# A change to a kernel

A Trainium2 kernel in raw Bass. Each change is traced through the code before it is run; then its result is given, and at the end why.

## The inputs

From the reference program:

~~~python
kernel_name = 'mk_cond_seq_d1_seqx_r4_0b3fc7'
_drawn_inputs = setup_inputs
def setup_inputs(seed: int=0):
    np.random.seed(seed)
    _w = jnp.asarray
    def _rec_inputs():
        import jax
        import jax.numpy as jnp
        _rk = jax.random.key(seed)
        x = -0.0003929 + 0.9999 * jax.random.normal(jax.random.fold_in(_rk, 1), (128, 64, 256), jnp.float32)
        _lenS = 64 - jax.random.randint(jax.random.fold_in(_rk, 7), (128,), 0, max(1, 64 // 4) + 1, jnp.int32)
        _lenS2 = 64 - jax.random.randint(jax.random.fold_in(_rk, 8), (128,), 0, max(1, 64 // 4) + 1, jnp.int32)
        cond_256 = -0.0209273 + 1.04763 * jax.random.normal(jax.random.fold_in(_rk, 11), (128, 64), jnp.float32)
        return (x, cond_256)
    x, cond_256 = _rec_inputs()
    def _L0_cond_setup():
        import jax, jax.numpy as jnp
        import numpy as np
        EPS = 1e-06
        def act_quant(x):
            scale = 127.0 / jnp.clip(jnp.max(jnp.abs(x), axis=-1, keepdims=True), 1e-05, None)
            return jnp.clip(jnp.round(x * scale), -128.0, 127.0) / scale
        def weight_quant(w):
            scale = 1.0 / jnp.clip(jnp.mean(jnp.abs(w)), 1e-05, None)
            return jnp.clip(jnp.round(w * scale), -1.0, 1.0) / scale
        key = jax.random.key(seed)
        k0, k1, k2, k3, k4 = jax.random.split(key, 5)
        B, S, D, FF, C = (4, 1024, 256, 1024, 64)
        return {'x': jax.random.normal(k0, (B, S, D), jnp.float32), 'cond': jax.random.normal(k1, (B, C), jnp.float32), 'norm_w': jax.random.normal(k2, (D, C), jnp.float32) * 0.02, 'up_w': jax.random.normal(k3, (2 * FF, D), jnp.float32) * 0.02, 'down_w': jax.random.normal(k4, (D, FF), jnp.float32) * 0.02}
    _L0_cond_all = _L0_cond_setup()
    _L0_cond_in = {k: v for k, v in _L0_cond_all.items() if k in ('norm_w', 'up_w', 'down_w')}
    del _L0_cond_all
    return {'x': x, 'cond_256': cond_256, 'L0_cond_norm_w': _L0_cond_in['norm_w'], 'L0_cond_up_w': _L0_cond_in['up_w'], 'L0_cond_down_w': _L0_cond_in['down_w']}
def setup_inputs(seed=0):
    import zlib
    import numpy as np
    out = dict(_drawn_inputs(seed))
    spreads = {}
    factors = {'cond_256': 8.0, 'L0_cond_norm_w': 8.0}
    for name, (base, spread) in spreads.items():
        noise = np.random.default_rng([zlib.crc32(name.encode()), seed]).standard_normal(out[name].shape)
        drawn = base * np.exp(spread * noise) if base else spread * noise
        out[name] = jnp.asarray(drawn.astype(out[name].dtype))
    for name, factor in factors.items():
        out[name] = (out[name] * factor).astype(out[name].dtype)
    return out
~~~

## The kernel

This version passes the check below. Parts that the changes do not touch are left out, as marked.

~~~python
import concourse.bass as bass
from concourse import mybir
from contextlib import ExitStack
def cond_bitlinear_ffn(nc: bass.Bass, x, cond_norm, up_wT, down_wT, out):
    fp32, fp16, bf16 = mybir.dt.float32, mybir.dt.float16, mybir.dt.bfloat16
    int16, int32 = mybir.dt.int16, mybir.dt.int32
    ALU, ACT, AX = mybir.AluOpType, mybir.ActivationFunctionType, mybir.AxisListType
    P = 128
    B, S, D = x.shape
    C = cond_norm.shape[0]
    FF = down_wT.shape[0]
    KD = D // P
    NF = FF // P
    NG = 4
    TOK = NG * P
    NT = B * S // TOK
    G = NT * NG
    BT = TOK // S
    SP_B = P // BT
    CW = 512
    NJ = FF // CW
    VAL, GATE = 0, 1
    AHEAD = 2
    F32G = 2
    XS, HS, QS, US, HA = 6, 3, 6, 3, 4
    DEQ = 16
    EPS = 1e-6
    QMIN = 1e-5
    TINY = 1e-30
    TOP = 2.0 ** 10
    EXP_BITS = 0x7F800000
    x_tiles = x.rearrange("b s d -> (b s) d").rearrange("(t p n) d -> t p (n d)", p=P, n=NG)
    out_tiles = out.rearrange("b s d -> (b s) d").rearrange("(t p n) d -> t p (n d)", p=P, n=NG)
    def quantised(g):
        return max(0, min(G, g - (2 if g < 12 else 1 if g < 20 else 0)))
    def downed(g):
        behind = 5 if g < 16 else 4 if g < 24 else 3 if g < G else 0
        return max(0, min(G, g - behind))
    def hcount(g):
        return g + 1 - F32G
    scale_dram = nc.dram_tensor("scale_dram", [B, D], fp32).ap()
    ctx = ExitStack()
    with ctx:
        def sb(name, shape, dt):
            return ctx.enter_context(nc.sbuf_tensor(name, shape, dt))
        def pb(name, shape, dt=fp32):
            return ctx.enter_context(nc.psum_tensor(name, shape, dt))
        def sem(name):
            return ctx.enter_context(nc.semaphore(name))
        ident = sb("ident", [P, P], fp32)
# ... lines 51 to 55 left out
        cn_sb = sb("cn_sb", [C, B + D], fp32)
        cond_sb, norm_sb = cn_sb[:, 0:B], cn_sb[:, B:B + D]
        scaleT = sb("scaleT", [P, KD, BT], fp32)
        hT32 = sb("hT32", [P, F32G, KD, P], fp32)
        cond_rep = sb("cond_rep", [C, BT, SP_B], fp32)
        scale_nat = sb("scale_nat", [P, D], fp32)
        scale_tok = sb("scale_tok", [P, 2, D], fp32)
        maxima = sb("maxima", [P, 1 + 2 * NJ], fp32)
        top = sb("top", [4, NJ], fp32)
        top_low = sb("top_low", [4, NJ], fp32)
        top_pow = sb("top_pow", [4, NJ], fp32)
        top_diag = sb("top_diag", [4, NJ, 4], fp32)
        power = sb("power", [P, 1 + 2 * NJ], fp32)
        recip = sb("recip", [P, 1 + 2 * NJ], fp32)
        comp = sb("comp", [P, NJ, 2], fp32)
        w_in = sb("w_in", [P, NJ, 2, KD, CW], fp32)
        w_hi = sb("w_hi", [P, NJ, 2, KD, CW], fp16)
        w_lo = sb("w_lo", [P, NJ, 2, KD, CW], fp16)
        dw = sb("dw", [P, NF, D], fp32)
        dw_abs = sb("dw_abs", [P, NF, D], bf16)
        dw_int = sb("dw_int", [P, NF, D], int16)
        dw_q = sb("dw_q", [P, NF, D], bf16)
        dsum = sb("dsum", [P, 1], fp32)
# ... lines 79 to 81 left out
        x_sb = sb("x_sb", [P, XS, NG, D], fp32)
# ... lines 83 to 85 left out
        rms = sb("rms", [P, 2, NG], fp32)
        rms_s = sb("rms_s", [P, 2, NG], fp32)
# ... lines 88 to 102 left out
        ps_gate = [pb(f"ps_gate{i}", [P, CW]) for i in range(US)]
        ps_val = [pb(f"ps_val{i}", [P, CW]) for i in range(US)]
        ps_y = [pb(f"ps_y{i}", [P, CW]) for i in range(2)]
        ps_awake, ps_scaleT, ps_rep = ps_gate[2], ps_val[2], ps_val[2]
        ps_xT, ps_nat, ps_chain = ps_y[0], ps_y[1], ps_y[1]
        cond_loaded = sem("cond_loaded")
        w_loaded = [[sem(f"w_loaded{j}{s}") for s in range(2)] for j in range(NJ)]
        dw_loaded = sem("dw_loaded")
        x_first = [sem(f"x_first{i}") for i in range(F32G)]
        x_loaded = [sem(f"x_loaded{i}") for i in range(XS)]
        scale_stored = sem("scale_stored")
        scale_loaded = [sem(f"scale_loaded{i}") for i in range(2)]
        hT_loaded = [sem(f"hT_loaded{i}") for i in range(HS)]
        qT_loaded = [sem(f"qT_loaded{i}") for i in range(QS)]
        y_stored = [sem(f"y_stored{i}") for i in range(2)]
        const_ready = sem("const_ready")
        rms_step = sem("rms_step")
        rms_ready = sem("rms_ready")
        lo_ready = sem("lo_ready")
        y_summed = sem("y_summed")
        setup_step = sem("setup_step")
        rep_ready = sem("rep_ready")
        scaleT_ready = sem("scaleT_ready")
        hT32_ready = sem("hT32_ready")
        scale_ready = sem("scale_ready")
        scale0_ready = sem("scale0_ready")
        wmax_ready = sem("wmax_ready")
        top_ready = sem("top_ready")
        recip_ready = sem("recip_ready")
        comp_ready = sem("comp_ready")
        wlo_ready = sem("wlo_ready")
        drec_ready = sem("drec_ready")
        dw_ready = sem("dw_ready")
        rms_s_ready = sem("rms_s_ready")
        hmul_ready = sem("hmul_ready")
        h_ready = sem("h_ready")
# ... lines 139 to 163 left out
        row_ready = sem("row_ready")
        spread_ready = sem("spread_ready")
        dtotal_ready = sem("dtotal_ready")
        gate_ready = sem("gate_ready")
        val_ready = sem("val_ready")
        y_ready = sem("y_ready")
        block = ctx.enter_context(nc.Block())
        @block.sync
        def _(sp):
            def load_w(j, s):
                sp.dma_start(w_in[:, j, s, :, :], up_wT[:, j, s, :, :]).then_inc(w_loaded[j][s], 16)
            def load_x(t):
                if t >= XS:
                    sp.wait_ge(y_summed, NG * (t - XS + 1))
                sp.dma_start(x_sb[:, t % XS, :, :].rearrange("p n d -> p (n d)"), x_tiles[t, :, :])\
                    .then_inc(x_loaded[t % XS], 16)
            def load_scale(t):
                if t == 1:
                    sp.wait_ge(scale_stored, 16)
                if t >= 2:
                    sp.wait_ge(hmul_ready, hcount(NG * (t - 1) - 1))
                rows = scale_dram[BT * t:BT * (t + 1), :].unsqueeze(1).broadcast_to([BT, SP_B, D])
                sp.dma_start(scale_tok[:, t % 2, :], rows).then_inc(scale_loaded[t % 2], 16)
            def turn_h(g):
                i = g - F32G
                sp.wait_ge(lo_ready, hcount(g))
                if i >= HS:
                    sp.wait_ge(val_ready, NJ * (g - HS + 1))
                sp.dma_start_transpose(out=hT[:, i % HS, :, :, :].rearrange("p s k t -> p (s k) t"),
                                       in_=h_hl[:, g % 2, :, :].rearrange("p s d -> p (s d)"))\
                    .then_inc(hT_loaded[i % HS], 16)
            def turn_q(g):
                sp.wait_ge(q_ready, g + 1)
                if g >= QS:
                    sp.wait_ge(y_ready, g - QS + 1)
                sp.dma_start_transpose(out=qT[:, g % QS, :, :], in_=q_bf[:, g % 2, :])\
                    .then_inc(qT_loaded[g % QS], 16)
            def store(t):
                sp.wait_ge(y_summed, NG * (t + 1))
                sp.dma_start(out_tiles[t, :, :], y_out[:, t % 2, :, :].rearrange("p n d -> p (n d)"))\
                    .then_inc(y_stored[t % 2], 16)
            sp.dma_start(cn_sb[:, :], cond_norm).then_inc(cond_loaded, 16)
            load_w(0, GATE)
            load_w(0, VAL)
            sp.dma_start(x_sb[:, 0, F32G:NG, :].rearrange("p n d -> p (n d)"), x_tiles[0, :, F32G * D:NG * D])\
                .then_inc(x_loaded[0], 16)
            load_w(1, GATE)
            load_w(1, VAL)
            load_x(1)
            sp.wait_ge(scale_ready, 1)
            sp.dma_start(scale_dram, scale_nat[:, :]).then_inc(scale_stored, 16)
            turn_h(2)
            load_scale(1)
            turn_h(3)
            sp.dma_start(dw[:, :, :], down_wT.rearrange("(f p) d -> p f d", p=P)).then_inc(dw_loaded, 16)
            load_x(2)
            for g in range(F32G, G + 2):
# ... lines 221 to 244 left out
        def _(pool):
            def rms_of(t, lo=0, hi=NG):
                i = t + 1 if t or lo else 0
                pool.wait_ge(msq_ready, i + 1)
                nc.gpsimd.tensor_tensor(msq_eps[:, t % 2, lo:hi], msq[:, t % 2, lo:hi], eps[:, lo:hi], ALU.add)\
                    .then_inc(rms_step, 1)
                pool.wait_ge(rms_step, i + 1)
                if t >= 2:
                    pool.wait_ge(rms_s_ready, t - 1)
                if t == 2:
                    pool.wait_ge(h_ready, NJ * F32G)
                nc.gpsimd.tensor_tensor(rms[:, t % 2, lo:hi], msq_eps[:, t % 2, lo:hi], half_neg[:, lo:hi], ALU.pow)\
                    .then_inc(rms_ready, 1)
            def low_part(g):
                pool.wait_ge(hi_ready, hcount(g))
                nc.gpsimd.tensor_tensor(h_hl[:, g % 2, 1, :], h[:, g % 2, :], h_hl[:, g % 2, 0, :], ALU.subtract)\
                    .then_inc(lo_ready, 1)
            def sum_y(g):
                t, n = g // NG, g % NG
                if n == 0 and t >= 2:
                    pool.wait_ge(y_stored[t % 2], 16 * (t // 2))
                pool.wait_ge(y_scaled, g + 1)
                nc.gpsimd.tensor_tensor(y_out[:, t % 2, n, :], y_sc[:, g % 2, :], x_sb[:, t % XS, n, :], ALU.add)\
                    .then_inc(y_summed, 1)
            nc.gpsimd.memset(half_neg[:, :], -0.5).then_inc(const_ready, 1)
            nc.gpsimd.memset(eps[:, :], EPS).then_inc(const_ready, 1)
            nc.gpsimd.memset(ident[:, :], 0.0).then_inc(const_ready, 1)
            nc.gpsimd.memset(ones[:, :], 1.0).then_inc(const_ready, 1)
            pool.wait_ge(const_ready, 4)
            nc.gpsimd.affine_select(out=ident[:, :], in_=ident[:, :], compare_op=ALU.not_equal, fill=1.0,
                                    base=0, pattern=[[-1, P]], channel_multiplier=1).then_inc(const_ready, 1)
            nc.gpsimd.memset(tmax_last[:, :], QMIN).then_inc(identb_ready, 1)
            pool.wait_ge(const_ready, 5)
            nc.gpsimd.tensor_copy(ident_bf[:, :], ident[:, :]).then_inc(identb_ready, 1)
            rms_of(0, 0, F32G)
            rms_of(0, F32G, NG)
            low_part(2)
            low_part(3)
            rms_of(1)
            for g in range(F32G, G + 2):
                if g + AHEAD < G:
                    low_part(g + AHEAD)
                for i in range(downed(g - 2), min(downed(g - 1), G - 1)):
                    sum_y(i)
                if g % NG == 1 and g // NG + 1 < NT:
                    rms_of(g // NG + 1)
        @block.scalar
        def _(act):
            def square(t, n):
                if t == 0 and n < F32G:
                    act.wait_ge(x_first[n], 16)
                elif n == 0 or (t == 0 and n == F32G):
                    act.wait_ge(x_loaded[t % XS], 16 * (t // XS + 1))
                if n == 0 and t >= 2:
                    act.wait_ge(rms_ready, t)
                return nc.scalar.activation(squares_out[:, t % 2, n, :], x_sb[:, t % XS, n, :], ACT.Square,
                                            scale=D ** -0.5, accum_out=msq[:, t % 2, n:n + 1])
            def high_part(g):
                i = g - F32G
                act.wait_ge(hmul_ready, hcount(g))
                if i >= 2:
                    act.wait_ge(hT_loaded[(i - 2) % HS], 16 * ((i - 2) // HS + 1))
                nc.scalar.copy(h_hl[:, g % 2, 0, :], h[:, g % 2, :]).then_inc(hi_ready, 1)
            def w_high(j):
                act.wait_ge(recip_ready, 1 + j)
                for s in (GATE, VAL):
                    col = 1 + 2 * j + s
                    nc.scalar.activation(w_hi[:, j, s, :, :], w_in[:, j, s, :, :], ACT.Copy,
                                         scale=recip[:, col:col + 1]).then_inc(whi_ready, 1)
            def gelu(u):
                g, j = u // NJ, u % NJ
                if g < F32G:
                    act.wait_ge(rms_ready, 1)
                    scale = rms[:, 0, g:g + 1]
                else:
                    scale = comp[:, j, GATE:GATE + 1]
                if g == F32G:
                    act.wait_ge(comp_ready, j + 1)
                if u >= US:
                    act.wait_ge(h_ready, u - US + 1)
                act.wait_ge(gate_ready, u + 1)
                nc.scalar.activation(gel[:, u % US, :], ps_gate[u % US][:, :], ACT.Gelu, scale=scale)\
                    .then_inc(gelu_ready, 1)
            def last_take():
                act.wait_ge(last_turned[0], 1)
                nc.scalar.copy(qT[:, (G - 1) % QS, 0:NF // NJ, :].rearrange("p f t -> p (f t)"),
                               ps_gate[2][:, :].bitcast(bf16)[:, 0:CW]).then_inc(last_qT[0], 1)
            def scale_y(g):
                if g >= 2:
                    act.wait_ge(y_summed, g - 1)
                act.wait_ge(deq_ready, g + 1)
                act.wait_ge(y_ready, g + 1)
                nc.scalar.activation(y_sc[:, g % 2, :], ps_y[g % 2][:, 0:D], ACT.Copy,
                                     scale=deq[:, g % DEQ:g % DEQ + 1]).then_inc(y_scaled, 1)
            for n in range(F32G):
                nc.scalar.dma_start(x_sb[:, 0, n, :], x_tiles[0, :, n * D:(n + 1) * D]).then_inc(x_first[n], 16)
            act.wait_ge(const_ready, 1)
            nc.scalar.activation(table[:, :], half_neg[:, 0:1], ACT.Gelu).then_inc(table_ready, 1)
            square(0, 0)
            square(0, 1).then_inc(msq_ready, 1)
            square(0, 2)
            square(0, 3).then_inc(msq_ready, 1)
            gelu(0)
            gelu(1)
            w_high(0)
            high_part(2)
            square(1, 0)
            square(1, 1)
            gelu(2)
            high_part(3)
            square(1, 2)
            square(1, 3).then_inc(msq_ready, 1)
            w_high(1)
            for g in range(F32G, G + 2):
                if g <= G:
                    gelu(NJ * g - 1)
                if g + AHEAD < G:
                    high_part(g + AHEAD)
                for i in range(downed(g - 2), min(downed(g - 1), G - 1)):
# ... lines 364 to 366 left out
                if g == 3:
                    act.wait_ge(dw_loaded, 16)
                    nc.scalar.activation(dw_abs[:, :, :], dw[:, :, :], ACT.Abs, accum_out=dsum[:, :])\
                        .then_inc(dsum_ready, 1)
                if g == 5:
                    act.wait_ge(drec_ready, 1)
                    nc.scalar.activation(dw_int[:, :, :], dw[:, :, :], ACT.Copy, scale=drec[:, 0:1])\
                        .then_inc(dwint_ready, 1)
# ... lines 375 to 383 left out
        def _(dve):
            count = [0]
            def chain(ins):
                count[0] += 1
                ins.then_inc(setup_step, 1)
                dve.wait_ge(setup_step, count[0])
            def power_of_two(i, lo, hi):
                n = hi - lo
                dve.wait_ge(row_ready, i + 1)
                chain(nc.vector.tensor_reduce(top[0:n, i:i + 1], ps_chain[0:n, 0:P], AX.X, ALU.max))
                chain(nc.vector.tensor_scalar(top_low[0:n, i:i + 1], top[0:n, i:i + 1], TINY, 1.0 / TOP, ALU.max, ALU.mult))
                chain(nc.vector.tensor_scalar(top_pow[0:n, i:i + 1].bitcast(int32), top_low[0:n, i:i + 1].bitcast(int32),
                                              EXP_BITS, None, ALU.bitwise_and))
                nc.vector.tensor_scalar(top_diag[0:n, i, 0:n], ident[0:n, 0:n], top_pow[0:n, i:i + 1], None, ALU.mult)\
                    .then_inc(top_ready, 1)
            def take_power(i, lo, hi):
                dve.wait_ge(spread_ready, i + 1)
                nc.vector.reciprocal(recip[:, lo:hi], ps_chain[:, P:P + hi - lo]).then_inc(recip_ready, 1)
                chain(nc.vector.tensor_copy(power[:, lo:hi], ps_chain[:, P:P + hi - lo]))
            def weight_comp(j):
                lo = 1 + 2 * j
                nc.vector.tensor_scalar(comp[:, j, :], power[:, lo:lo + 2], power[:, 0:1], None, ALU.mult)\
                    .then_inc(comp_ready, 1)
            def first_scale():
                dve.wait_ge(scaleT_summed, 1)
                nc.vector.tensor_scalar(scaleT[:, :, :].rearrange("p k b -> p (k b)"), ps_scaleT[:, 0:KD * BT], 1.0, None,
                                        ALU.add).then_inc(scaleT_ready, 1)
                dve.wait_ge(scaleT_ready, 1)
            def take_xT(g):
                dve.wait_ge(xT_turned, g + 1)
                nc.vector.tensor_tensor(hT32[:, g, :, :].rearrange("p k (b s) -> p (k b) s", s=SP_B),
                                        ps_xT[:, 0:D].rearrange("p (c s) -> p c s", s=SP_B),
                                        scaleT[:, :, :].rearrange("p k b -> p (k b)").unsqueeze(2)
                                        .broadcast_to([P, KD * BT, SP_B]), ALU.mult).then_inc(hT32_ready, 1)
            def scale_max():
                dve.wait_ge(nat_summed, 1)
                nc.vector.tensor_scalar(scale_nat[:, :], ps_nat[:, 0:D], 1.0, None, ALU.add).then_inc(scale_ready, 1)
                dve.wait_ge(scale_ready, 1)
                nc.vector.tensor_reduce(maxima[:, 0:1], scale_nat[:, :], AX.X, ALU.max, apply_absolute_value=True)\
                    .then_inc(wmax_ready, 1)
            def scale_first_tile():
                dve.wait_ge(rep_summed, 1)
                nc.vector.tensor_scalar(scale_tok[:, 0, :], ps_rep[:, 0:D], 1.0, None, ALU.add)\
                    .then_inc(scale0_ready, 1)
            def weight_max(j, s):
                col = 1 + 2 * j + s
                dve.wait_ge(w_loaded[j][s], 16)
                nc.vector.tensor_reduce(maxima[:, col:col + 1], w_in[:, j, s, :, :], AX.XY, ALU.max,
                                        apply_absolute_value=True).then_inc(wmax_ready, 1)
            def weight_low(j, s):
                col = 1 + 2 * j + s
                dve.wait_ge(whi_ready, 2 * j + (1 if s == GATE else 2))
                nc.vector.scalar_tensor_tensor(w_lo[:, j, s, :, :], w_in[:, j, s, :, :], recip[:, col:col + 1],
                                               w_hi[:, j, s, :, :], ALU.mult, ALU.subtract).then_inc(wlo_ready, 1)
            def scale_rms(t):
                dve.wait_ge(rms_ready, t + 2)
                nc.vector.tensor_scalar(rms_s[:, t % 2, :], rms[:, t % 2, :], recip[:, 0:1], None, ALU.mult)\
                    .then_inc(rms_s_ready, 1)
            def scale_h(g):
                t, n = g // NG, g % NG
                if n == 0 or g == F32G:
                    dve.wait_ge(rms_s_ready, t + 1)
                    dve.wait_ge(x_loaded[t % XS], 16 * (t // XS + 1))
                    if t == 0:
                        dve.wait_ge(scale0_ready, 1)
                    else:
                        dve.wait_ge(scale_loaded[t % 2], 16 * ((t + 1) // 2 if t % 2 else t // 2))
                if hcount(g) > 2:
                    dve.wait_ge(lo_ready, hcount(g) - 2)
                nc.vector.scalar_tensor_tensor(h[:, g % 2, :], x_sb[:, t % XS, n, :], rms_s[:, t % 2, n:n + 1],
                                               scale_tok[:, t % 2, :], ALU.mult, ALU.mult).then_inc(hmul_ready, 1)
            def combine(u):
                g, j = u // NJ, u % NJ
                if g < F32G:
                    dve.wait_ge(rms_ready, 1)
                    scale = rms[:, 0, g:g + 1]
                else:
                    scale = comp[:, j, VAL:VAL + 1]
                if g == F32G:
                    dve.wait_ge(comp_ready, j + 1)
                dve.wait_ge(gelu_ready, u + 1)
                dve.wait_ge(val_ready, u + 1)
                nc.vector.scalar_tensor_tensor(act_h[:, g % HA, j, :], ps_val[u % US][:, :], scale, gel[:, u % US, :],
                                               ALU.mult, ALU.mult).then_inc(h_ready, 1)
            def token_scale(g):
                i = g % 2
                dve.wait_ge(h_ready, NJ * (g + 1))
                nc.vector.tensor_reduce(tmax[:, i:i + 1], act_h[:, g % HA, :, :], AX.XY, ALU.max,
                                        apply_absolute_value=True).then_inc(tmax_ready, 1)
                dve.wait_ge(tmax_ready, g + 1)
                nc.vector.tensor_scalar(tclip[:, i:i + 1], tmax[:, i:i + 1], QMIN, None, ALU.max)\
                    .then_inc(tclip_ready, 1)
                dve.wait_ge(tclip_ready, g + 1)
                nc.vector.reciprocal(trec[:, i:i + 1], tclip[:, i:i + 1]).then_inc(trec_ready, 1)
            def dequant_scale(g):
                if g >= DEQ:
                    dve.wait_ge(y_scaled, g - DEQ + 1)
                nc.vector.tensor_scalar(deq[:, g % DEQ:g % DEQ + 1], tclip[:, g % 2:g % 2 + 1], dmean127[:, 0:1], None,
                                        ALU.mult).then_inc(deq_ready, 1)
            def quantise(g):
                i = g % 2
                dve.wait_ge(trec_ready, g + 1)
                nc.vector.tensor_scalar(q_int[:, i, :], act_h[:, g % HA, :, :].rearrange("p j c -> p (j c)"),
                                        trec[:, i:i + 1], 127.0, ALU.mult, ALU.mult).then_inc(qint_ready, 1)
                if g >= 2:
                    dve.wait_ge(qT_loaded[(g - 2) % QS], 16 * ((g - 2) // QS + 1))
                dve.wait_ge(qint_ready, g + 1)
                nc.vector.tensor_copy(q_bf[:, i, :], q_int[:, i, :]).then_inc(q_ready, 1)
            def last_part(lo, hi, i):
                u = NJ * G - 1
                dve.wait_ge(gelu_ready, u + 1)
                dve.wait_ge(last_half, i + 1)
                nc.vector.scalar_tensor_tensor(act_h[:, (G - 1) % HA, NJ - 1, lo:hi], ps_val[(u + i) % US][:, 0:hi - lo],
                                               comp[:, NJ - 1, VAL:VAL + 1], gel[:, u % US, lo:hi], ALU.mult, ALU.mult)\
                    .then_inc(last_h, 1)
                dve.wait_ge(last_h, i + 1)
                nc.vector.tensor_reduce(tmax_last[:, 1 + i:2 + i], act_h[:, (G - 1) % HA, NJ - 1, lo:hi], AX.X, ALU.max,
                                        apply_absolute_value=True).then_inc(last_max, 1)
            def last_group():
                g, i = G - 1, (G - 1) % 2
                dve.wait_ge(identb_ready, 1)
                dve.wait_ge(h_ready, NJ * G - 1)
                nc.vector.tensor_reduce(tmax_last[:, 0:1], act_h[:, g % HA, 0, :], AX.X, ALU.max,
                                        apply_absolute_value=True).then_inc(last_max, 1)
                last_part(0, CW // 2, 0)
                last_part(CW // 2, CW, 1)
                dve.wait_ge(last_max, 3)
                nc.vector.tensor_reduce(tclip[:, i:i + 1], tmax_last[:, :], AX.X, ALU.max).then_inc(tclip_ready, 1)
                dve.wait_ge(tclip_ready, g + 1)
                nc.vector.reciprocal(trec[:, i:i + 1], tclip[:, i:i + 1]).then_inc(trec_ready, 1)
                quantise(g)
                dequant_scale(g)
                dve.wait_ge(last_turned[1], 1)
                nc.vector.tensor_copy(qT[:, g % QS, NF // NJ:NF, :].rearrange("p f t -> p (f t)"),
                                      ps_gate[0][:, :].bitcast(bf16)[:, 0:CW]).then_inc(last_qT[1], 1)
                dve.wait_ge(deq_ready, g + 1)
                dve.wait_ge(y_ready, g + 1)
                nc.vector.scalar_tensor_tensor(y_out[:, (NT - 1) % 2, NG - 1, :], ps_y[g % 2][:, 0:D],
                                               deq[:, g % DEQ:g % DEQ + 1], x_sb[:, (NT - 1) % XS, NG - 1, :],
                                               ALU.mult, ALU.add).then_inc(last_y, 1)
            def down_weight_mean():
                dve.wait_ge(dtotal_ready, 1)
                chain(nc.vector.tensor_scalar(dmean[:, :], ps_y[1][:, 0:1], 1.0 / (D * FF), QMIN, ALU.mult, ALU.max))
                nc.vector.reciprocal(drec[:, :], dmean[:, :]).then_inc(drec_ready, 1)
                chain(nc.vector.tensor_scalar(dmean127[:, :], dmean[:, :], 1.0 / 127.0, None, ALU.mult))
            def ternary_down_weights():
                dve.wait_ge(dwint_ready, 1)
                nc.vector.tensor_scalar(dw_q[:, :, :], dw_int[:, :, :], 1.0, -1.0, ALU.min, ALU.max)\
                    .then_inc(dw_ready, 1)
            dve.wait_ge(cond_loaded, 16)
            nc.vector.tensor_copy(cond_rep[:, :, :], cond_sb[:, 0:BT].unsqueeze(2).broadcast_to([C, BT, SP_B]))\
                .then_inc(rep_ready, 1)
            dve.wait_ge(const_ready, 5)
            first_scale()
            take_xT(0)
            scale_max()
            weight_max(0, GATE)
            weight_max(0, VAL)
            take_xT(1)
            scale_first_tile()
            power_of_two(0, 0, 3)
            weight_max(1, GATE)
            take_power(0, 0, 3)
            dve.wait_ge(recip_ready, 1)
            scale_rms(0)
            weight_max(1, VAL)
            scale_h(2)
            weight_comp(0)
            combine(0)
            power_of_two(1, 3, 5)
            scale_h(3)
            weight_low(0, GATE)
            take_power(1, 3, 5)
            weight_low(0, VAL)
            weight_comp(1)
            combine(1)
            dve.wait_ge(recip_ready, 2)
            weight_low(1, GATE)
            combine(2)
            weight_low(1, VAL)
            for g in range(F32G, G):
                if g + AHEAD < G:
                    if (g + AHEAD) % NG == 0:
                        scale_rms((g + AHEAD) // NG)
                    scale_h(g + AHEAD)
                combine(NJ * g - 1)
# ... lines 570 to 577 left out
                combine(NJ * g)
                if g == 5:
                    ternary_down_weights()
            last_group()
        @block.tensor
        def _(pe):
            def keep_awake(n):
                for _ in range(n):
                    nc.tensor.transpose(ps_awake[:, 0:P], ident[:, :], ident[:, :])
            def first_scale():
                for k in range(KD):
                    ins = nc.tensor.matmul(ps_scaleT[:, k * BT:(k + 1) * BT], norm_sb[:, k * P:(k + 1) * P],
                                           cond_sb[:, 0:BT], start=True, stop=True)
                ins.then_inc(scaleT_summed, 1)
            def turn_x(g):
                pe.wait_ge(x_first[g], 16)
                if g >= 1:
                    pe.wait_ge(hT32_ready, g)
                for k in range(KD):
                    ins = nc.tensor.transpose(ps_xT[:, k * P:(k + 1) * P], x_sb[:, 0, g, k * P:(k + 1) * P], ident[:, :])
                ins.then_inc(xT_turned, 1)
            def rows(i, lo, hi, ready):
                pe.wait_ge(wmax_ready, ready)
                if i >= 1:
                    pe.wait_ge(recip_ready, i)
                nc.tensor.transpose(ps_chain[0:hi - lo, 0:P], maxima[:, lo:hi], ident[:, :]).then_inc(row_ready, 1)
            def spread(i, lo, hi):
                pe.wait_ge(top_ready, i + 1)
                n = hi - lo
                nc.tensor.matmul(ps_chain[:, P:P + n], ones[0:n, :], top_diag[0:n, i, 0:n], start=True, stop=True)\
                    .then_inc(spread_ready, 1)
            def project_f32(bank, g, j, s):
                for k in range(KD):
                    ins = nc.tensor.matmul(bank[:, :], hT32[:, g, k, :], w_in[:, j, s, k, :], start=(k == 0),
                                           stop=(k == KD - 1))
                return ins
            def project(bank, g, j, s):
                hs = hT[:, (g - F32G) % HS, :, :, :]
                for k in range(KD):
                    nc.tensor.matmul(bank[:, :], hs[:, 0, k, :], w_hi[:, j, s, k, :], start=(k == 0), stop=False)
                    if g == F32G and k == 0:
                        pe.wait_ge(wlo_ready, 2 * j + (1 if s == GATE else 2))
                    nc.tensor.matmul(bank[:, :], hs[:, 0, k, :], w_lo[:, j, s, k, :], start=False, stop=False)
                for k in range(KD):
                    ins = nc.tensor.matmul(bank[:, :], hs[:, 1, k, :], w_hi[:, j, s, k, :], start=False,
                                           stop=(k == KD - 1))
                return ins
            def half(u, s):
                g, j = u // NJ, u % NJ
                if u >= US:
                    if s == GATE:
                        pe.wait_ge(gelu_ready, u - US + 1)
                    else:
                        pe.wait_ge(h_ready, u - US + 1)
                if g < F32G:
                    if g == 0:
                        pe.wait_ge(w_loaded[j][s], 16)
                    if j == 0 and s == GATE:
                        pe.wait_ge(hT32_ready, g + 1)
                else:
                    if g == F32G:
                        pe.wait_ge(whi_ready, 2 * j + (1 if s == GATE else 2))
                    if j == 0 and s == GATE:
                        pe.wait_ge(hT_loaded[(g - F32G) % HS], 16 * ((g - F32G) // HS + 1))
                into = project_f32 if g < F32G else project
                if s == GATE:
                    into(ps_gate[u % US], g, j, s).then_inc(gate_ready, 1)
                else:
                    into(ps_val[u % US], g, j, s).then_inc(val_ready, 1)
            def last_val():
                g, j, u = G - 1, NJ - 1, NJ * G - 1
                hs = hT[:, (g - F32G) % HS, :, :, :]
                for i in range(2):
                    lo, hi = i * CW // 2, (i + 1) * CW // 2
                    pe.wait_ge(h_ready, u - US + 1 + i)
                    bank = ps_val[(u + i) % US]
                    parts = [(hs[:, p, k, :], w, k) for p, w in ((0, w_hi), (0, w_lo), (1, w_hi)) for k in range(KD)]
                    for m, (left, w, k) in enumerate(parts):
                        ins = nc.tensor.matmul(bank[:, 0:CW // 2], left, w[:, j, VAL, k, lo:hi], start=(m == 0),
                                               stop=(m == len(parts) - 1))
                    ins.then_inc(last_half, 1)
            def last_turn():
                pe.wait_ge(identb_ready, 2)
                pe.wait_ge(gelu_ready, NJ * G)
                pe.wait_ge(q_ready, G)
                for j in range(NJ):
                    bank = (ps_gate[2], ps_gate[0])[j][:, :].bitcast(bf16)
                    for f in range(NF // NJ):
                        c = j * CW + f * P
                        ins = nc.tensor.transpose(bank[:, f * P:(f + 1) * P], q_bf[:, (G - 1) % 2, c:c + P], ident_bf[:, :])
                    ins.then_inc(last_turned[j], 1)
            def last_down():
                g = G - 1
                pe.wait_ge(y_scaled, g - 1)
                for f in range(NF):
                    if f % (NF // NJ) == 0:
                        pe.wait_ge(last_qT[f // (NF // NJ)], 1)
                    ins = nc.tensor.matmul(ps_y[g % 2][:, 0:D], qT[:, g % QS, f, :], dw_q[:, f, :], start=(f == 0),
                                           stop=(f == NF - 1))
                ins.then_inc(y_ready, 1)
            def down(g):
                if g == 0:
                    pe.wait_ge(dw_ready, 1)
                if g >= 2:
                    pe.wait_ge(y_scaled, g - 1)
                pe.wait_ge(qT_loaded[g % QS], 16 * (g // QS + 1))
                for f in range(NF):
                    ins = nc.tensor.matmul(ps_y[g % 2][:, 0:D], qT[:, g % QS, f, :], dw_q[:, f, :], start=(f == 0),
                                           stop=(f == NF - 1))
                ins.then_inc(y_ready, 1)
            pe.wait_ge(const_ready, 5)
            keep_awake(6)
            pe.wait_ge(cond_loaded, 16)
            first_scale()
            turn_x(0)
            nc.tensor.matmul(ps_nat[:, 0:D], cond_sb, norm_sb, start=True, stop=True).then_inc(nat_summed, 1)
            half(0, GATE)
            turn_x(1)
            pe.wait_ge(rep_ready, 1)
            pe.wait_ge(scaleT_ready, 1)
            nc.tensor.matmul(ps_rep[:, 0:D], cond_rep[:, :, :].rearrange("c b s -> c (b s)"), norm_sb,
                             start=True, stop=True).then_inc(rep_summed, 1)
            half(0, VAL)
            pe.wait_ge(scale_ready, 1)
            rows(0, 0, 3, 3)
            half(1, GATE)
            spread(0, 0, 3)
            half(1, VAL)
            half(2, GATE)
            rows(1, 3, 5, 5)
            pe.wait_ge(scale0_ready, 1)
            half(2, VAL)
            spread(1, 3, 5)
            half(3, GATE)
            half(3, VAL)
            for g in range(F32G, G + 1):
                if g < G:
                    for u in range(NJ * g, NJ * (g + 1)):
                        half(u, GATE)
# ... lines 717 to 720 left out
                if g == 3:
                    pe.wait_ge(dsum_ready, 1)
                    nc.tensor.matmul(ps_y[1][:, 0:1], ones[:, :], dsum[:, :], start=True, stop=True)\
                        .then_inc(dtotal_ready, 1)
# ... lines 725 to 729 left out
def chunks_first(up_w):
    ff, k = 512, 128
    w = up_w.reshape(2, up_w.shape[0] // (2 * ff), ff, up_w.shape[1] // k, k)
    return w.transpose(4, 1, 0, 3, 2).copy()
def kernel(x, cond_256, L0_cond_norm_w, L0_cond_up_w, L0_cond_down_w):
# ... lines 735 to 745 left out
    args = [nc.dram_tensor(name, a.shape, _mybir.dt.from_np(a.dtype), kind="ExternalInput").ap()
            for name, a in laid_out.items()]
    out = nc.dram_tensor("out", laid_out["x"].shape, _mybir.dt.float32, kind="ExternalOutput").ap()
# ... lines 749 to 752 left out
~~~

## The check

Each version is built for the chip and then run in the instruction-level simulator with its race detector on. The run must end, and the outputs must be finite and agree with the reference within bounds. A version can fail by a data race, a semaphore race, a deadlock, NaN or inf, wrong values, a read of memory that it has not written, or a refusal by the build. The simulator fills memory that was never written with NaN and refuses most reads of bytes that still belong to an earlier tile. The race detector takes semaphore waits and drains, with what follows from them, as order. Queue order serves between TensorE's matmuls and transposes, except in the row-tile case below; on another engine it does not order a compute instruction's write after an earlier compute instruction's read, whatever the distance. It also counts as data races, when nothing orders them, two engines on one PSUM bank and 32-partition quadrant, reads included; two matmuls from different row tiles of one tiling mode into one bank and quadrant; and two Pool instructions in which different Q7 cores both read or both write the same 16 partitions, the cores being counted from each operand's start partition. A wait on an engine's compute instruction covers its earlier compute instructions. Most reads of SBUF or PSUM bytes last written under another tensor's name are refused, padding included.

## Change 1, to the kernel above

~~~diff
--- before.py
+++ after.py
@@ -27,7 +27,7 @@
     EPS = 1e-6
     QMIN = 1e-5
     TINY = 1e-30
-    TOP = 2.0 ** 10
+    TOP, H_ROOM = 2.0 ** 14, 2.0 ** -4
     EXP_BITS = 0x7F800000
     x_tiles = x.rearrange("b s d -> (b s) d").rearrange("(t p n) d -> t p (n d)", p=P, n=NG)
     out_tiles = out.rearrange("b s d -> (b s) d").rearrange("(t p n) d -> t p (n d)", p=P, n=NG)
@@ -60,7 +60,7 @@
         cond_rep = sb("cond_rep", [C, BT, SP_B], fp32)
         scale_nat = sb("scale_nat", [P, D], fp32)
         scale_tok = sb("scale_tok", [P, 2, D], fp32)
-        maxima = sb("maxima", [P, 1 + 2 * NJ], fp32)
+        bounds = sb("bounds", [P, 1 + 2 * NJ], fp32)
         top = sb("top", [4, NJ], fp32)
         top_low = sb("top_low", [4, NJ], fp32)
         top_pow = sb("top_pow", [4, NJ], fp32)
@@ -69,6 +69,8 @@
         recip = sb("recip", [P, 1 + 2 * NJ], fp32)
         comp = sb("comp", [P, NJ, 2], fp32)
         w_in = sb("w_in", [P, NJ, 2, KD, CW], fp32)
+        w_abs = sb("w_abs", [P, 2, KD, CW], bf16)
+        warm = sb("warm", [P, CW], bf16)
         w_hi = sb("w_hi", [P, NJ, 2, KD, CW], fp16)
         w_lo = sb("w_lo", [P, NJ, 2, KD, CW], fp16)
         dw = sb("dw", [P, NF, D], fp32)
@@ -107,6 +109,7 @@
         ps_xT, ps_nat, ps_chain = ps_y[0], ps_y[1], ps_y[1]
         cond_loaded = sem("cond_loaded")
         w_loaded = [[sem(f"w_loaded{j}{s}") for s in range(2)] for j in range(NJ)]
+        w_first = [sem(f"w_first{k}") for k in range(KD)]
         dw_loaded = sem("dw_loaded")
         x_first = [sem(f"x_first{i}") for i in range(F32G)]
         x_loaded = [sem(f"x_loaded{i}") for i in range(XS)]
@@ -122,6 +125,8 @@
         y_summed = sem("y_summed")
         setup_step = sem("setup_step")
         rep_ready = sem("rep_ready")
+        warm_ready = sem("warm_ready")
+        wsum_ready = sem("wsum_ready")
         scaleT_ready = sem("scaleT_ready")
         hT32_ready = sem("hT32_ready")
         scale_ready = sem("scale_ready")
@@ -129,6 +134,7 @@
         wmax_ready = sem("wmax_ready")
         top_ready = sem("top_ready")
         recip_ready = sem("recip_ready")
+        power_ready = sem("power_ready")
         comp_ready = sem("comp_ready")
         wlo_ready = sem("wlo_ready")
         drec_ready = sem("drec_ready")
@@ -170,6 +176,8 @@
         block = ctx.enter_context(nc.Block())
         @block.sync
         def _(sp):
+            def load_first(n):
+                sp.dma_start(x_sb[:, 0, n, :], x_tiles[0, :, n * D:(n + 1) * D]).then_inc(x_first[n], 16)
             def load_w(j, s):
                 sp.dma_start(w_in[:, j, s, :, :], up_wT[:, j, s, :, :]).then_inc(w_loaded[j][s], 16)
             def load_x(t):
@@ -202,8 +210,10 @@
                 sp.wait_ge(y_summed, NG * (t + 1))
                 sp.dma_start(out_tiles[t, :, :], y_out[:, t % 2, :, :].rearrange("p n d -> p (n d)"))\
                     .then_inc(y_stored[t % 2], 16)
-            sp.dma_start(cn_sb[:, :], cond_norm).then_inc(cond_loaded, 16)
-            load_w(0, GATE)
+            load_first(0)
+            for k in range(KD):
+                sp.dma_start(w_in[:, 0, GATE, k, :], up_wT[:, 0, GATE, k, :]).then_inc(w_first[k], 16)
+            load_first(1)
             load_w(0, VAL)
             sp.dma_start(x_sb[:, 0, F32G:NG, :].rearrange("p n d -> p (n d)"), x_tiles[0, :, F32G * D:NG * D])\
                 .then_inc(x_loaded[0], 16)
@@ -305,6 +315,11 @@
                 if i >= 2:
                     act.wait_ge(hT_loaded[(i - 2) % HS], 16 * ((i - 2) // HS + 1))
                 nc.scalar.copy(h_hl[:, g % 2, 0, :], h[:, g % 2, :]).then_inc(hi_ready, 1)
+            def weight_sum(j, s):
+                col = 1 + 2 * j + s
+                act.wait_ge(w_loaded[j][s], 16)
+                nc.scalar.activation(w_abs[:, s, :, :], w_in[:, j, s, :, :], ACT.Abs, accum_out=bounds[:, col:col + 1])\
+                    .then_inc(wsum_ready, 1)
             def w_high(j):
                 act.wait_ge(recip_ready, 1 + j)
                 for s in (GATE, VAL):
@@ -336,8 +351,7 @@
                 act.wait_ge(y_ready, g + 1)
                 nc.scalar.activation(y_sc[:, g % 2, :], ps_y[g % 2][:, 0:D], ACT.Copy,
                                      scale=deq[:, g % DEQ:g % DEQ + 1]).then_inc(y_scaled, 1)
-            for n in range(F32G):
-                nc.scalar.dma_start(x_sb[:, 0, n, :], x_tiles[0, :, n * D:(n + 1) * D]).then_inc(x_first[n], 16)
+            nc.scalar.dma_start(cn_sb[:, :], cond_norm).then_inc(cond_loaded, 16)
             act.wait_ge(const_ready, 1)
             nc.scalar.activation(table[:, :], half_neg[:, 0:1], ACT.Gelu).then_inc(table_ready, 1)
             square(0, 0)
@@ -345,16 +359,18 @@
             square(0, 2)
             square(0, 3).then_inc(msq_ready, 1)
             gelu(0)
+            weight_sum(1, GATE)
+            w_high(0)
+            weight_sum(1, VAL)
             gelu(1)
-            w_high(0)
             high_part(2)
             square(1, 0)
             square(1, 1)
+            w_high(1)
             gelu(2)
-            high_part(3)
             square(1, 2)
             square(1, 3).then_inc(msq_ready, 1)
-            w_high(1)
+            high_part(3)
             for g in range(F32G, G + 2):
                 if g <= G:
                     gelu(NJ * g - 1)
@@ -399,10 +415,11 @@
             def take_power(i, lo, hi):
                 dve.wait_ge(spread_ready, i + 1)
                 nc.vector.reciprocal(recip[:, lo:hi], ps_chain[:, P:P + hi - lo]).then_inc(recip_ready, 1)
-                chain(nc.vector.tensor_copy(power[:, lo:hi], ps_chain[:, P:P + hi - lo]))
+                nc.vector.tensor_copy(power[:, lo:hi], ps_chain[:, P:P + hi - lo]).then_inc(power_ready, 1)
             def weight_comp(j):
                 lo = 1 + 2 * j
-                nc.vector.tensor_scalar(comp[:, j, :], power[:, lo:lo + 2], power[:, 0:1], None, ALU.mult)\
+                dve.wait_ge(power_ready, j + 1)
+                nc.vector.tensor_scalar(comp[:, j, :], power[:, lo:lo + 2], power[:, 0:1], 1.0 / H_ROOM, ALU.mult, ALU.mult)\
                     .then_inc(comp_ready, 1)
             def first_scale():
                 dve.wait_ge(scaleT_summed, 1)
@@ -419,7 +436,7 @@
                 dve.wait_ge(nat_summed, 1)
                 nc.vector.tensor_scalar(scale_nat[:, :], ps_nat[:, 0:D], 1.0, None, ALU.add).then_inc(scale_ready, 1)
                 dve.wait_ge(scale_ready, 1)
-                nc.vector.tensor_reduce(maxima[:, 0:1], scale_nat[:, :], AX.X, ALU.max, apply_absolute_value=True)\
+                nc.vector.tensor_reduce(bounds[:, 0:1], scale_nat[:, :], AX.X, ALU.max, apply_absolute_value=True)\
                     .then_inc(wmax_ready, 1)
             def scale_first_tile():
                 dve.wait_ge(rep_summed, 1)
@@ -427,8 +444,12 @@
                     .then_inc(scale0_ready, 1)
             def weight_max(j, s):
                 col = 1 + 2 * j + s
-                dve.wait_ge(w_loaded[j][s], 16)
-                nc.vector.tensor_reduce(maxima[:, col:col + 1], w_in[:, j, s, :, :], AX.XY, ALU.max,
+                if (j, s) == (0, GATE):
+                    for k in range(KD):
+                        dve.wait_ge(w_first[k], 16)
+                else:
+                    dve.wait_ge(w_loaded[j][s], 16)
+                nc.vector.tensor_reduce(bounds[:, col:col + 1], w_in[:, j, s, :, :], AX.XY, ALU.max,
                                         apply_absolute_value=True).then_inc(wmax_ready, 1)
             def weight_low(j, s):
                 col = 1 + 2 * j + s
@@ -437,7 +458,7 @@
                                                w_hi[:, j, s, :, :], ALU.mult, ALU.subtract).then_inc(wlo_ready, 1)
             def scale_rms(t):
                 dve.wait_ge(rms_ready, t + 2)
-                nc.vector.tensor_scalar(rms_s[:, t % 2, :], rms[:, t % 2, :], recip[:, 0:1], None, ALU.mult)\
+                nc.vector.tensor_scalar(rms_s[:, t % 2, :], rms[:, t % 2, :], recip[:, 0:1], H_ROOM, ALU.mult, ALU.mult)\
                     .then_inc(rms_s_ready, 1)
             def scale_h(g):
                 t, n = g // NG, g % NG
@@ -530,37 +551,36 @@
                 dve.wait_ge(dwint_ready, 1)
                 nc.vector.tensor_scalar(dw_q[:, :, :], dw_int[:, :, :], 1.0, -1.0, ALU.min, ALU.max)\
                     .then_inc(dw_ready, 1)
+            nc.vector.memset(warm[:, :], 1.0).then_inc(warm_ready, 1)
+            dve.wait_ge(const_ready, 5)
+            first_scale()
+            take_xT(0)
             dve.wait_ge(cond_loaded, 16)
             nc.vector.tensor_copy(cond_rep[:, :, :], cond_sb[:, 0:BT].unsqueeze(2).broadcast_to([C, BT, SP_B]))\
                 .then_inc(rep_ready, 1)
-            dve.wait_ge(const_ready, 5)
-            first_scale()
-            take_xT(0)
+            weight_max(0, GATE)
             scale_max()
-            weight_max(0, GATE)
             weight_max(0, VAL)
+            power_of_two(0, 0, 3)
+            take_power(0, 0, 3)
             take_xT(1)
             scale_first_tile()
-            power_of_two(0, 0, 3)
-            weight_max(1, GATE)
-            take_power(0, 0, 3)
             dve.wait_ge(recip_ready, 1)
             scale_rms(0)
-            weight_max(1, VAL)
             scale_h(2)
             weight_comp(0)
             combine(0)
+            weight_low(0, GATE)
             power_of_two(1, 3, 5)
+            weight_low(0, VAL)
+            take_power(1, 3, 5)
+            weight_comp(1)
             scale_h(3)
-            weight_low(0, GATE)
-            take_power(1, 3, 5)
-            weight_low(0, VAL)
-            weight_comp(1)
             combine(1)
             dve.wait_ge(recip_ready, 2)
             weight_low(1, GATE)
+            weight_low(1, VAL)
             combine(2)
-            weight_low(1, VAL)
             for g in range(F32G, G):
                 if g + AHEAD < G:
                     if (g + AHEAD) % NG == 0:
@@ -581,9 +601,9 @@
             last_group()
         @block.tensor
         def _(pe):
-            def keep_awake(n):
+            def keep_awake(n, cols):
                 for _ in range(n):
-                    nc.tensor.transpose(ps_awake[:, 0:P], ident[:, :], ident[:, :])
+                    nc.tensor.matmul(ps_awake[:, 0:cols], warm[:, 0:P], warm[:, 0:cols], start=True, stop=True)
             def first_scale():
                 for k in range(KD):
                     ins = nc.tensor.matmul(ps_scaleT[:, k * BT:(k + 1) * BT], norm_sb[:, k * P:(k + 1) * P],
@@ -596,22 +616,29 @@
                 for k in range(KD):
                     ins = nc.tensor.transpose(ps_xT[:, k * P:(k + 1) * P], x_sb[:, 0, g, k * P:(k + 1) * P], ident[:, :])
                 ins.then_inc(xT_turned, 1)
-            def rows(i, lo, hi, ready):
-                pe.wait_ge(wmax_ready, ready)
-                if i >= 1:
-                    pe.wait_ge(recip_ready, i)
-                nc.tensor.transpose(ps_chain[0:hi - lo, 0:P], maxima[:, lo:hi], ident[:, :]).then_inc(row_ready, 1)
+            def rows(i, lo, hi):
+                if i == 0:
+                    pe.wait_ge(wmax_ready, 3)
+                    pe.wait_ge(scale_ready, 1)
+                else:
+                    pe.wait_ge(wsum_ready, 2)
+                    pe.wait_ge(power_ready, i)
+                nc.tensor.transpose(ps_chain[0:hi - lo, 0:P], bounds[:, lo:hi], ident[:, :]).then_inc(row_ready, 1)
             def spread(i, lo, hi):
                 pe.wait_ge(top_ready, i + 1)
                 n = hi - lo
                 nc.tensor.matmul(ps_chain[:, P:P + n], ones[0:n, :], top_diag[0:n, i, 0:n], start=True, stop=True)\
                     .then_inc(spread_ready, 1)
-            def project_f32(bank, g, j, s):
+            def project_f32(bank, g, j, s, between):
                 for k in range(KD):
+                    if k == 1 and between:
+                        between()
+                    if (g, j, s) == (0, 0, GATE):
+                        pe.wait_ge(w_first[k], 16)
                     ins = nc.tensor.matmul(bank[:, :], hT32[:, g, k, :], w_in[:, j, s, k, :], start=(k == 0),
                                            stop=(k == KD - 1))
                 return ins
-            def project(bank, g, j, s):
+            def project(bank, g, j, s, between):
                 hs = hT[:, (g - F32G) % HS, :, :, :]
                 for k in range(KD):
                     nc.tensor.matmul(bank[:, :], hs[:, 0, k, :], w_hi[:, j, s, k, :], start=(k == 0), stop=False)
@@ -622,7 +649,7 @@
                     ins = nc.tensor.matmul(bank[:, :], hs[:, 1, k, :], w_hi[:, j, s, k, :], start=False,
                                            stop=(k == KD - 1))
                 return ins
-            def half(u, s):
+            def half(u, s, between=None):
                 g, j = u // NJ, u % NJ
                 if u >= US:
                     if s == GATE:
@@ -630,7 +657,7 @@
                     else:
                         pe.wait_ge(h_ready, u - US + 1)
                 if g < F32G:
-                    if g == 0:
+                    if g == 0 and (j, s) != (0, GATE):
                         pe.wait_ge(w_loaded[j][s], 16)
                     if j == 0 and s == GATE:
                         pe.wait_ge(hT32_ready, g + 1)
@@ -641,9 +668,9 @@
                         pe.wait_ge(hT_loaded[(g - F32G) % HS], 16 * ((g - F32G) // HS + 1))
                 into = project_f32 if g < F32G else project
                 if s == GATE:
-                    into(ps_gate[u % US], g, j, s).then_inc(gate_ready, 1)
+                    into(ps_gate[u % US], g, j, s, between).then_inc(gate_ready, 1)
                 else:
-                    into(ps_val[u % US], g, j, s).then_inc(val_ready, 1)
+                    into(ps_val[u % US], g, j, s, between).then_inc(val_ready, 1)
             def last_val():
                 g, j, u = G - 1, NJ - 1, NJ * G - 1
                 hs = hT[:, (g - F32G) % HS, :, :, :]
@@ -685,29 +712,26 @@
                     ins = nc.tensor.matmul(ps_y[g % 2][:, 0:D], qT[:, g % QS, f, :], dw_q[:, f, :], start=(f == 0),
                                            stop=(f == NF - 1))
                 ins.then_inc(y_ready, 1)
+            pe.wait_ge(warm_ready, 1)
+            keep_awake(5, CW)
             pe.wait_ge(const_ready, 5)
-            keep_awake(6)
+            turn_x(0)
             pe.wait_ge(cond_loaded, 16)
             first_scale()
-            turn_x(0)
             nc.tensor.matmul(ps_nat[:, 0:D], cond_sb, norm_sb, start=True, stop=True).then_inc(nat_summed, 1)
             half(0, GATE)
+            half(0, VAL, lambda: rows(0, 0, 3))
+            spread(0, 0, 3)
             turn_x(1)
             pe.wait_ge(rep_ready, 1)
             pe.wait_ge(scaleT_ready, 1)
             nc.tensor.matmul(ps_rep[:, 0:D], cond_rep[:, :, :].rearrange("c b s -> c (b s)"), norm_sb,
                              start=True, stop=True).then_inc(rep_summed, 1)
-            half(0, VAL)
-            pe.wait_ge(scale_ready, 1)
-            rows(0, 0, 3, 3)
             half(1, GATE)
-            spread(0, 0, 3)
-            half(1, VAL)
-            half(2, GATE)
-            rows(1, 3, 5, 5)
+            half(1, VAL, lambda: rows(1, 3, 5))
+            half(2, GATE, lambda: spread(1, 3, 5))
             pe.wait_ge(scale0_ready, 1)
             half(2, VAL)
-            spread(1, 3, 5)
             half(3, GATE)
             half(3, VAL)
             for g in range(F32G, G + 1):
~~~

### Trace

1. Hunks in order.
- Constants: `TOP` goes from 2^10 to 2^14, and `H_ROOM` = 2^-4 is added.
- `maxima` becomes `bounds` [P,5] fp32. New SBUF: `w_abs` [P,2,2,512] bf16 and `warm` [P,512] bf16.
- New semaphores: `w_first[0..1]`, `warm_ready`, `wsum_ready`, `power_ready`.
- SP: x groups 0 and 1 load here. The (0,GATE) weight loads as two k chunks, and cn_sb moves to the ACT queue.
- ACT: `weight_sum(1,·)` fills bounds columns 3 and 4; `w_high` and `high_part` are reordered.
- DVE: setup is reordered, `weight_max(1,·)` is gone, and the power copy leaves `chain`. `H_ROOM` enters `scale_rms` and 1/H_ROOM enters `weight_comp`.
- PE: warm-up uses `warm`. `rows` and `spread(1, 3, 5)` are issued between the k steps of a half.

2. Sizes. x is (128,64,256), so TOK=512, BT=8, SP_B=16, NT=16, G=64, KD=2, NJ=2, NF=8. The new SBUF is 4096+1024 bytes per partition. The large printed buffers (x_sb 24576, w_in 16384, w_hi and w_lo 8192 each, dw 8192, three 4096 dw copies) leave wide room below 208 KiB. Some allocations are left out, so no full total is formed.

3. Does any reader still wait on the unposted `w_loaded[0][GATE]`? `weight_max(0,GATE)` takes both `w_first[k]`. `half` has `if g == 0 and (j, s) != (0, GATE)`, and `project_f32` waits `w_first[k]` before each k for (0,0,GATE). `weight_sum` is only called with j=1. None remain. ACT's `w_high(0)` reads both chunks behind recip_ready 1, which DVE posts after its load waits, so the loads are ordered through that wait.

4. w_in[1] on DVE: the removed `weight_max(1,·)` carried the waits on w_loaded[1]. `weight_low(1,s)` now waits whi_ready 3 and 4. Those come from ACT after `weight_sum` waited on `w_loaded[1][s]`, so the order follows transitively.

5. PE start. `warm` is memset by DVE with warm_ready 1, and PE waits for it. The matmuls take bf16 [128,128] and [128,512] into ps_gate[2], a single 2 KiB bank. No other engine reads that bank before half(2,GATE), a TensorE write to the full array. `turn_x(0)` needs ident (const_ready 5) and x_first[0]. `first_scale` follows cond_loaded, which is now posted from ACT's queue. DVE's first_scale waits scaleT_summed and take_xT(0) waits xT_turned 1. The copy into cond_rep waits cond_loaded, and PE waits rep_ready before reading it.

6. Bank ps_y[1] holds both ps_nat and ps_chain. The nat matmul is read by scale_max, which posts scale_ready. rows(0) waits wmax_ready 3 (GATE max, scale max, VAL max) and scale_ready. power_of_two(0) reads under row_ready 1, and its chained wait precedes top_ready 1, so spread(0) does not meet that read. take_power(0) makes two reads, and the later one posts power_ready 1; rows(1) waits `power_ready, i` = 1. spread(1) waits top_ready 2. Does the later dtotal matmul into this bank at g=3 clear take_power(1)'s copy? PE's half(4,VAL) had waited h_ready 2, which is combine(1). That is behind the copy on DVE, and a wait on a compute instruction covers the engine's earlier compute instructions.

7. Interrupted accumulation. half(0,VAL) runs k=0 in ps_val[0], then the rows(0) transpose in ps_y[1], then k=1. The Trainium skill's PSUM page says the starting matmul clears written bits only in its own bank and quadrants. The open groups in ps_val[0], ps_val[1] and ps_gate[2] therefore keep their bits. The small-K spread (3 rows, then 2) and the full-K rows in ps_chain are separated by DVE waits, so row tiles do not collide there.

8. Does the new order deadlock?
- PE in half(0,VAL) needs three DVE maxima. DVE needs first_scale, xT, nat and the loads, all earlier on PE.
- spread(0) needs top 1, from DVE's power_of_two(0), which needs only rows(0). DVE then does take_power(0), and only afterwards take_xT(1) and scale_first_tile, for which PE has moved on to turn_x(1) and rep.
- rows(1) in half(1,VAL) needs wsum 2. ACT passes gelu(0) (gate 1), sum, w_high(0) (recip 1), sum; none of these needs half(1).
- DVE before power_of_two(1) needs rms_ready 2, gelu 1, val 1 and whi 1, all available.
- spread(1) sits in half(2,GATE), after hT32_ready 2. DVE posts top 2 after row 2, then weight_low(0,VAL), then take_power(1).
- ACT reaches w_high(1) after gate 2, hmul 1 and x_loaded[1], and waits recip 2. gelu(2) then has gate 3. high_part(3) has hmul 2 from scale_h(3), which needs nothing later from ACT. combine(1) has gelu 2, and combine(2) follows whi 4.
- Pool: low_part(2), low_part(3) on hi_ready 2, rms_of(1) on msq_ready 3; ACT supplies both. SP turn_h follows lo_ready 1 and 2. PE half(3) needs gelu 1 and h 1.
No cycle appears.

9. DVE hazards. power is read by weight_comp after `power_ready, j + 1`. recip columns 0 to 2 are read behind recip_ready 1, and columns 3 and 4 behind recip_ready 2. `setup_step` keeps matching `count`, since the power copy left both. half(2,VAL) into ps_val[2] waits scale0_ready, which covers the ps_rep read. turn_x(1) waits hT32_ready 1 before rewriting ps_y[0].

10. bounds bytes: columns 0 to 2 come from DVE and columns 3 and 4 from ACT's `accum_out`. rows(0) reads 0:3 and rows(1) reads 3:5 after wsum 2. All 128 partitions are written before the transpose. w_abs is never read, and each s slice is written once. An fp32 accumulator beside a bf16 output is the same form that dw_abs and dsum have.

11. Values. Chunk 0 weights: recip is 1/2^floor(log2(max/TOP)), so |w·recip| < 2^15, below fp16's 65504. Chunk 1: the partition sum bounds each |w|, so there is no overflow. A sum near 16 against w near 0.02 leaves w_hi around 20 to 40, with w_lo near 2^-7, so fp16 precision suffices.
Is h safe? |scale·recip0| < 2^15, times 2^-4 is under 2^11, and normalised x is at most 16, so |h| < 2^15. Without H_ROOM that would overflow.
Undoing it: comp = power_w·power_0·16 cancels recip_w·recip_0/16 exactly, being powers of two. Groups 0 and 1 use unscaled fp32 weights and rms, so they are untouched.

12. The lines left out lie outside the hunks. `between=None` keeps plain calls of `half` valid, and `project` accepts the extra argument.

13. Weighing: no fault was reached. The riskiest new access is rows(1) overwriting ps_chain while DVE may still copy power; `pe.wait_ge(power_ready, i)` closes it. The fp16 range is the next risk, and `H_ROOM` closes it. The forecast is that the version passes.

Verdict before the run: it passes the check (chance of passing: 88 in 100).

### Result

The version passed the check. It also gave the right result on a Trainium2 chip.

## Why change 1 passed

A near version failed with a data race:

~~~text
PsumBankConflict: PSUM bank conflict (core 0): PE WRITE(ps_y1) and the earlier DVE READ(ps_y1) both use PSUM bank 7, partitions 0-31, and nothing orders them: the earlier instruction is DVE instruction #14 and engine PE is only synchronized with DVE instructions through #13.
Prior Instruction I-1852 : DVE TensorCopy out=[dt.float32@power_set:[[5, 128], [1, 3]]] in=[dt.float32@ps_y1_set+128:[[512, 128], [1, 3]]]  update:S[setup_step]++1
[cut]
~~~

From that version to this one:

~~~diff
--- before.py
+++ after.py
@@ -135,4 +135,5 @@
         top_ready = sem("top_ready")
         recip_ready = sem("recip_ready")
+        power_ready = sem("power_ready")
         comp_ready = sem("comp_ready")
         wlo_ready = sem("wlo_ready")
@@ -415,7 +416,8 @@
                 dve.wait_ge(spread_ready, i + 1)
                 nc.vector.reciprocal(recip[:, lo:hi], ps_chain[:, P:P + hi - lo]).then_inc(recip_ready, 1)
-                chain(nc.vector.tensor_copy(power[:, lo:hi], ps_chain[:, P:P + hi - lo]))
+                nc.vector.tensor_copy(power[:, lo:hi], ps_chain[:, P:P + hi - lo]).then_inc(power_ready, 1)
             def weight_comp(j):
                 lo = 1 + 2 * j
+                dve.wait_ge(power_ready, j + 1)
                 nc.vector.tensor_scalar(comp[:, j, :], power[:, lo:lo + 2], power[:, 0:1], 1.0 / H_ROOM, ALU.mult, ALU.mult)\
                     .then_inc(comp_ready, 1)
@@ -621,5 +623,5 @@
                 else:
                     pe.wait_ge(wsum_ready, 2)
-                    pe.wait_ge(recip_ready, i)
+                    pe.wait_ge(power_ready, i)
                 nc.tensor.transpose(ps_chain[0:hi - lo, 0:P], bounds[:, lo:hi], ident[:, :]).then_inc(row_ready, 1)
             def spread(i, lo, hi):
~~~

The weakest place is bank `ps_y1`, shared by `ps_nat` and `ps_chain`. `take_power(0, 0, 3)` reads `ps_chain[:, P:P + hi - lo]` twice: the `reciprocal` posts `recip_ready`, then the `tensor_copy` into `power` reads the bank again. `rows(1, 3, 5)` on PE next writes `ps_chain[0:hi - lo, 0:P]`, other columns of the same bank, partitions 0-31.

The near version had `pe.wait_ge(recip_ready, i)`, which covers DVE only through the reciprocal. Its message says so: the unordered read is `DVE TensorCopy` into `power_set` from `ps_y1_set+128`, three columns, instruction #14, with PE synchronized only through #13. The three columns fit `take_power(0, 0, 3)`, and PE's next write to that bank is the `rows(1, 3, 5)` transpose.

Here the copy posts `power_ready` and `rows` waits `pe.wait_ge(power_ready, i)`, so both reads are covered. The deciding rule is the check's, and the PSUM page has it too: two engines on one bank and 32-partition quadrant need an order, even at different columns.

In the kernel before the change the PE wait was also on `recip_ready`. There `rows(1, 3, 5, 5)` also waited `wmax_ready` 5, whose last increment, `weight_max(1, VAL)`, follows the copy on DVE. The change removed that maximum.

The trace in hindsight. The forecast was right, and step 6 decided it: the later of the two `take_power(0)` reads posts `power_ready` 1, and `rows(1)` waits for it. Step 13 names the same access as the riskiest.

Step 11 holds at "normalised x is at most 16, so |h| < 2^15": the scale is under 2^11 after `H_ROOM`, and 2^11 times 16 is 2^15 = 32768, below fp16's 65504. Step 8 holds at "PE half(3) needs gelu 1 and h 1": for u = 3 both waits are for u - US + 1 = 1. 

Step 2 left allocations uncounted and step 12 left lines unread; the build and the passing run settle both doubts, and the deadlock question of step 8.

To carry over. When a change removes a reduction whose later semaphore count also covered an earlier PSUM read, check that a wait ahead of the next TensorE write to that bank still covers the last read of it, not only the first of two.
